# A change to a kernel

A Trainium2 kernel in raw Bass. Each change is traced through the code before it is run; then its result is given, and at the end why.

## The inputs

From the reference program:

~~~python
kernel_name = 'mk_adaln_ffn_d2_seqx_r4_0ea196'
~~~

The reference program's inputs, by name, type and shape:

~~~text
x: float32 [8, 512, 256]
itok_B_0_8: int32 [8]
itok_B_0_7: int32 [8]
L0_cond_W1: float32 [10, 256, 64]
L0_cond_b1: float32 [10, 64]
L0_cond_W2: float32 [10, 64, 256]
L0_cond_b2: float32 [10, 256]
L0_cond_gamma: float32 [10, 256]
L0_cond_beta: float32 [10, 256]
L0_ffn_W1: float32 [1024, 256]
L0_ffn_b1: float32 [1024]
L0_ffn_W2: float32 [256, 1024]
L0_ffn_b2: float32 [256]
L1_cond_weight: float32 [8, 256, 256]
L1_cond_bias: float32 [8, 256]
L1_ffn_w1: float32 [1024, 256]
L1_ffn_conv_w: float32 [1024, 1, 3]
L1_ffn_conv_b: float32 [1024]
L1_ffn_w2: float32 [256, 1024]
~~~

## The kernel

This version passes the check below. Parts that the changes do not touch are left out, as marked.

~~~python
from contextlib import ExitStack
import numpy as np
import concourse.bass as bass
from concourse import mybir
ALU = mybir.AluOpType
ACT = mybir.ActivationFunctionType
AX_X = mybir.AxisListType.X
F32 = mybir.dt.float32
F16 = mybir.dt.float16
BF16 = mybir.dt.bfloat16
I32 = mybir.dt.int32
U16 = mybir.dt.uint16
P = 128
OFFSET = 1536.0
ROUND = float(3 << 22) + 0x6600
QMAX = 127.0
INTEGER = float(3 << 22)
CODE = 128.0
UNIT = 2.0 ** -24
QEPS = 1e-5
LN_EPS = 1e-5
def build_program(nc, t):
    B, S, D = t["x"].shape
    H = t["w1a"].shape[1]
    A = t["cw1"].shape[2]
    L = t["cw1"].shape[0]
    NS = t["cwl1"].shape[0]
    KD = D // P
    KH = H // P
    TB = S // P
    HS = S // 2
    HH = H // 2
    PAIRS = B * TB // 2
    NW = float(H * D)
    assert TB == 4 and KD == 2 and KH == 8 and S == 512 and A == 64 and B % 2 == 0
    with ExitStack() as ctx:
        def sb(name, shape, dt=F32):
            return ctx.enter_context(nc.sbuf_tensor(name, shape, dt))
        def sem(name):
            return ctx.enter_context(nc.semaphore(name))
        def sems(name, n):
            return [sem(f"{name}{k}") for k in range(n)]
        def wait(eng, s, n):
            if isinstance(n, int) and n <= 0:
                return
            eng.wait_ge(s, n)
        psum = ctx.enter_context(nc.psum_tensor("banks", [P, 8, 512], F32))
        def bank(k, n=1):
            return psum[:, k, :] if n == 1 else psum[:, k:k + n, :]
        def bank16(k, dt):
            return psum[:, k, :].bitcast(dt)
# ... lines 52 to 120 left out
        BANK_AD, BANK_DN, BANK_QT, BANK_UP, BANK_GB = 0, 1, 2, 3, 7
        BANK_TOTAL = [BANK_UP + 3, BANK_UP + 3, BANK_AD, BANK_AD]
        def bank_hidden(b):
            return BANK_UP + 2 if b == 1 else BANK_AD
# ... lines 125 to 133 left out
        PAIR = TB // 2
# ... lines 135 to 197 left out
        def tokens(b):
            return xs[:, PAIR * b:PAIR * (b + 1), :, :].rearrange("p n a d -> p (n a) d")
# ... lines 200 to 221 left out
        def wide_bits(b, k):
            return b == B - 1 and k >= 2
        def silu_out(b, k):
            if wide_bits(b, k):
                return spare[:, 2 * (k - 2):2 * (k - 1), :].rearrange("p f s -> p (f s)")
            return g1[k % 2][:, :]
        def bank_c(b, k):
            return 3 if b == B - 1 and k % 2 == 1 else 5
        BANK_W = {(2, 0): 0, (2, 1): 7, (3, 0): 2, (3, 1): 5}
# ... lines 231 to 233 left out
        def bank_x(b):
            return 0
        def bank_y(b, k):
            if k == 1:
                return bank_x(b)
            return BANK_GB if b == 0 else 2
        BANK_U = [3, 4, 7]
        KT = KH // 2
# ... lines 242 to 281 left out
        def item(ap, n):
            return ap[bass.ds(n, 1)].squeeze(0)
        def on(op, b, *k):
            if 0 <= b < B:
                op(b, *k)
        def later(op, b):
            if b > 0:
                on(op, b)
        def once(s, at, op, *k):
            if s == at:
                op(*k)
        def tile(b, j):
            return TB * b + j + 1
        def pair(b, p):
            return PAIR * b + p + 1
        def before(sem_of, b, j, n):
            m = len(sem_of)
            return (sem_of[j - n], b + 1) if j >= n else (sem_of[j - n + m], b)
        def run(first, slot2, ending):
            first()
            for s in range(3, B + 1):
                slot2(s)
            ending()
# ... lines 305 to 326 left out
            def load_langs():
                sp.dma_start(langs[:, :], t["ids0"].to_broadcast([L, B])).then_inc(s_langs, 16)
            def load_affine():
                sp.dma_start(affine[:, 0, :], t["gamma"]).then_inc(s_ldgb, 16)
                sp.dma_start(affine[:, 1, :], t["beta"]).then_inc(s_ldgb, 16)
            def load_weights(n):
                sp.dma_start(raw[n].rearrange("p (k h) -> p k h", k=[KD, KH][n % 2]),
                             t[["w1a", "w2a", "w1b", "w2b"][n]].rearrange("(k p) h -> p k h", p=P)) \
                    .then_inc(s_raw[n], 16)
            def transpose1(b, j):
                sp.wait_ge(s_r1[j], b + 1)
                wait(sp, s_dn, tile(b - 1, j))
                sp.dma_start_transpose(q1T[j][:, :, :].bitcast(U16), r1[j][:, :]).then_inc(s_q1T[j], 16)
# ... lines 340 to 352 left out
            def store2(b, k):
                sp.wait_ge(p_o[k], b + 1)
                sp.dma_start(out_tiles[b, k], tokens(b)[:, k, :]).then_inc(p_st[k % 2], 16)
# ... lines 356 to 372 left out
            def load_ids():
                sp.dma_start(ids_sb[:, B:2 * B], t["ids1"]).then_inc(s_ids, 16)
            def load_table():
                sp.wait_ge(s_tabz, 1)
                for r in (32, 64, 96):
                    sp.dma_start(table32[r:r + NS, :], t["bl1"]).then_inc(s_ldtab, 16)
            def load_taps():
                sp.dma_start(taps[:, :, :], t["taps"].rearrange("(k p) j -> p k j", p=P)).then_inc(s_const, 16)
                sp.dma_start(convb[:, :], t["convb"]).then_inc(s_const, 16)
            def load_first_rows():
                sp.dma_start(xT[0][:, :, :], xT_tiles[0]).then_inc(s_ldT[0], 16)
# ... lines 384 to 397 left out
            def ending():
                store2(5, 3); store2(6, 0); store2(6, 1); store2(6, 2); store2(6, 3); store2(7, 0); store2(7, 1)
                store2(7, 2); store2(7, 3)
# ... lines 401 to 404 left out
        def _(act):
            def load_first_tokens(p):
                act.dma_start(tokens(0)[:, 2 * p:2 * p + 2, :], x_tiles[0][:, 2 * p:2 * p + 2, :]).then_inc(s_ldx0[p], 16)
            def load_identity():
                act.dma_start(id32[:, :], t["ident"]).then_inc(s_ldid, 16)
# ... lines 410 to 415 left out
            def load_bias2():
                act.dma_start(b2f[:, :], t["b2a"].to_broadcast([P, D])).then_inc(s_ldb2, 16)
            act.wait_ge(s_ones, 1)
            act.activation(tiny[:, :], ones[:, 0:1], ACT.Gelu)
            def scaled_weights(n):
                act.wait_ge(s_wsc, 2 * n + 2)
                act.activation(raw[n], raw[n], ACT.Copy, scale=iws[:, n:n + 1], bias=INTEGER).then_inc(s_wround, 1)
            def ternary(n):
                act.wait_ge(s_wclip, n)
                act.activation(tern[n][:, :], raw[n], ACT.Copy, bias=-INTEGER).then_inc(s_tern[n], 1)
            def identities():
                act.wait_ge(s_ldid, 16)
                act.activation(id16[:, :], id32[:, :], ACT.Copy)
                act.activation(idb[:, :], id32[:, :], ACT.Copy).then_inc(s_ident, 1)
            def weight_sum(n):
                act.wait_ge(s_raw[n], 16)
                wait(act, s_wsum, n)
                act.activation(junk, raw[n], ACT.Abs, accum_out=wsum[:, n:n + 1]).then_inc(s_wsum, 1)
            def bias_leading():
                act.wait_ge(s_wsc, 2)
                act.wait_ge(s_ldb1, 48)
                act.activation(bias9b[:, :], b1row[:, :], ACT.Copy, scale=iws[:, 0:1]).then_inc(s_b1, 1)
            def bias_scaled():
                act.wait_ge(s_b1, 1)
                act.activation(b1row[:, :], b1row[:, :], ACT.Copy, scale=iws[:, 0:1]).then_inc(s_b1, 1)
            def bias_middle():
                act.wait_ge(s_b1, 3)
                act.activation(bias9b[64:P, :], b1rest[64:P, :], ACT.Copy).then_inc(s_b1, 1)
            def load_rows(b):
                par = b % 2
                wait(act, s_hmm, b - 1)
                act.dma_start(xT[par][:, :, :], xT_tiles[b]).then_inc(s_ldT[par], 16)
            def load_tokens(b):
                par = b % 2
                wait(act, s_xx, pair(b - 2, 1))
                act.dma_start(tokens(b), x_tiles[b]).then_inc(s_ldx[par], 16)
# ... lines 452 to 460 left out
            def affine_columns():
                act.wait_ge(s_gbc, 1)
                act.activation(affineT[:, :, :], columns, ACT.Copy).then_inc(s_gbT, 1)
# ... lines 464 to 490 left out
            def round1(b, j):
                act.wait_ge(s_qs1, tile(b, j))
                wait(act, s_q1T[j], 16 * b)
                act.activation(r1[j][:, :], g1[j % 2][:, :], ACT.Copy, scale=qs1[j % 2][:, 0:1],
                               bias=CODE).then_inc(s_r1[j], 1)
            def dequant_down1(b, k):
                act.wait_ge(s_dn, tile(b, 2 + k))
                act.wait_ge(s_dq1, pair(b, 1))
                wait(act, s_x1[1], b)
                act.activation(down[:, k, :], bank(BANK_DN)[:, k * D:(k + 1) * D], ACT.Copy,
                               scale=dq1[1][:, k:k + 1]).then_inc(s_down, 1)
            def lead(b, k):
                act.wait_ge(p_xT[k], b + 1)
                wait(act, p_lin[k], b)
                act.activation(x2T[:, 2 * k:2 * k + 2, :, :].rearrange("p a k c -> p (a k c)"),
                               bank(bank_x(b)), ACT.Copy).then_inc(p_xTe[k], 1)
            def round_y(b, k):
                wait(act, p_yT, b)
                act.wait_ge(p_qsy, b + 1)
                for a in range(2):
                    ins = act.activation(ry[:, 2 * k + a, :], bank(bank_y(b, k))[:, a * D:(a + 1) * D], ACT.Copy,
                                         scale=qsy[:, 2 * k + a:2 * k + a + 1], bias=ROUND)
                ins.then_inc(p_ry[k], 1)
            def lead_q(b):
                act.wait_ge(p_yT, b + 1)
                wait(act, p_up, KH * (b - 1))
                act.activation(yT[b % 2][:, :, :], bank16(bank_y(b, 0), F16).rearrange("p (k s) -> p k s", k=KD),
                               ACT.Copy, bias=-OFFSET).then_inc(p_yTe, 1)
            def lead_scales(b):
                act.wait_ge(p_bc, b + 1)
                if b == 0:
                    act.wait_ge(s_zg, PAIRS)
                    act.wait_ge(s_ssq, PAIRS)
                wait(act, p_a, KH * (b - 1))
                act.activation(dqb[b % 2][:, :], bank(bank_x(b)), ACT.Copy).then_inc(p_bce, 1)
            def last_tap(b, f):
                g = KH * b + f
                act.wait_ge(p_a, g + 1)
                if g == 0:
                    act.wait_ge(s_const, 32)
                    act.wait_ge(p_pad, 1)
                act.activation(bank(BANK_U[g % 3]), apad[:, f, 2:S + 2], ACT.Copy,
                               scale=taps[:, f, 2:3]).then_inc(p_last, 1)
            def silu(b, k):
                act.wait_ge(p_cT[k], b + 1)
                if wide_bits(b, k):
                    act.wait_ge(p_cT[TB - 1], b)
                else:
                    if b == 0 and k < 2:
                        act.wait_ge(s_r1[k + 2], B)
                    wait(act, p_r2[(k + 2) % TB], b + 1 if k >= 2 else b)
                act.activation(silu_out(b, k), bank(bank_c(b, k), 2), ACT.Silu).then_inc(p_silu[k], 1)
            def round2(b, k):
                act.wait_ge(p_qs2[k], b + 1)
                if b == 0:
                    act.wait_ge(s_q1T[k], 16 * B)
                wait(act, p_q2T[k], 16 * b)
                act.activation(r2[k][:, :], silu_out(b, k), ACT.Copy, scale=qs2[k][:, 0:1],
                               bias=CODE).then_inc(p_r2[k], 1)
            def round_wide(k):
                act.wait_ge(p_qs2[k], B)
                act.activation(wide[k][:, 0:HH], silu_out(B - 1, k)[:, 0:HH], ACT.Copy, scale=qs2[k][:, 0:1],
                               bias=ROUND).then_inc(p_wide[0], 1)
            def untranspose_wide(k):
                act.wait_ge(p_wideT[0], k - 1)
                wait(act, p_dn[k], B - 1)
                act.activation(wideT[k][:, 0:KT, :].rearrange("p f c -> p (f c)"),
                               bank16(BANK_W[k, 0], F16)[:, 0:KT * P], ACT.Copy, bias=-OFFSET).then_inc(p_wideTe[0], 1)
            def dequant2(b, k):
                act.wait_ge(p_dn[k], b + 1)
                act.wait_ge(p_dq2, TB * b + k + 1)
                if b == 0:
                    act.wait_ge(s_x1[1], B)
                wait(act, p_o[k], b)
                act.activation(down[:, k // 2, :], bank(BANK_D2)[:, (k % 2) * D:(k % 2 + 1) * D], ACT.Copy,
                               scale=dq2[k][:, 0:1]).then_inc(p_part, 1)
            def slot2(s):
                on(last_tap, s - 1, 2)
                on(last_tap, s - 1, 3)
                on(silu, s - 2, 0)
                on(last_tap, s - 1, 4)
                on(round2, s - 3, 3)
                on(last_tap, s - 1, 5)
                on(silu, s - 2, 1)
                on(dequant2, s - 3, 1)
                on(round_y, s, 0)
                on(round_y, s, 1)
                on(last_tap, s - 1, 6)
                on(round2, s - 2, 0)
                on(lead_scales, s)
                on(last_tap, s - 1, 7)
                on(silu, s - 2, 2)
                on(lead_q, s)
                on(lead, s + 1, 0)
                on(round2, s - 2, 1)
                on(last_tap, s, 0)
                on(silu, s - 2, 3)
                on(dequant2, s - 3, 3)
                on(lead, s + 1, 1)
                on(last_tap, s, 1)
            def first():
                load_first_tokens(0); load_bias_rows(); load_identity(); load_first_tokens(1); adapter_hidden(0)
                load_bias2(); load_rows(1); identities(); weight_sum(0); load_tokens(1); squares(0, 0); load_rows(2)
                squares(0, 1); bias_leading(); affine_columns(); bias_scaled(); load_tokens(2); adapter_hidden(1)
                weight_sum(1); bias_middle(); squares(1, 0); round_z(0, 0); adapter_hidden(2); load_tokens(3)
                scaled_weights(1); untranspose_z(0, 0); round_z(0, 1); squares(1, 1); load_rows(3); gelu(0, 0)
                squares(2, 0); gelu(0, 1); load_rows(4); untranspose_z(0, 1); weight_sum(2); ternary(1); round_z(1, 0)
                gelu(0, 2); adapter_hidden(3); squares(2, 1); load_tokens(4); untranspose_z(1, 0); gelu(0, 3)
                scaled_weights(2); load_rows(5); gelu(1, 0); round_z(1, 1); weight_sum(3); gelu(1, 1)
                untranspose_z(1, 1); dequant_down1(0, 0); squares(3, 0); round_z(2, 0); squares(3, 1); gelu(1, 2)
                load_tokens(5); gelu(1, 3); adapter_hidden(4); untranspose_z(2, 0); round_z(2, 1); dequant_down1(0, 1)
                untranspose_z(2, 1); gelu(2, 0); squares(4, 0); gelu(2, 1); round_z(3, 0); load_rows(6)
                scaled_weights(3); adapter_hidden(5); squares(4, 1); gelu(2, 2); load_tokens(6); dequant_down1(1, 0)
                untranspose_z(3, 0); dequant_down1(1, 1); round_z(3, 1); gelu(2, 3); gelu(3, 0); untranspose_z(3, 1)
                squares(5, 0); load_rows(7); gelu(3, 1); round_z(4, 0); squares(5, 1); adapter_hidden(6); gelu(3, 2)
                dequant_down1(2, 0); ternary(2); dequant_down1(2, 1); gelu(3, 3); round_z(4, 1); load_tokens(7)
                untranspose_z(4, 0); ternary(3); squares(6, 0); gelu(4, 0); squares(6, 1); adapter_hidden(7)
                untranspose_z(4, 1); round_z(5, 0); gelu(4, 1); gelu(4, 2); dequant_down1(3, 0); untranspose_z(5, 0)
                round_z(5, 1); gelu(4, 3); dequant_down1(3, 1); round_z(6, 0); squares(7, 0); untranspose_z(5, 1)
                gelu(5, 0); gelu(5, 1); lead(0, 0); squares(7, 1); gelu(5, 2); untranspose_z(6, 0)
                dequant_down1(4, 0); round_z(6, 1); lead(0, 1); gelu(5, 3); untranspose_z(6, 1); gelu(6, 0)
                dequant_down1(4, 1); round_z(7, 0); gelu(6, 1); gelu(6, 2); untranspose_z(7, 0); gelu(6, 3)
                round_z(7, 1); dequant_down1(5, 0); gelu(7, 0); dequant_down1(5, 1); untranspose_z(7, 1); gelu(7, 1)
                round_y(0, 0); round_y(0, 1); gelu(7, 2); lead_scales(0); lead_q(0); lead(1, 0); last_tap(0, 0)
                last_tap(0, 1); last_tap(0, 2); lead(1, 1); dequant_down1(6, 0); last_tap(0, 3); last_tap(0, 4)
                last_tap(0, 5); round_y(1, 0); round_y(1, 1); gelu(7, 3); dequant_down1(6, 1); lead_scales(1)
                lead_q(1); last_tap(0, 6); lead(2, 0); last_tap(0, 7); last_tap(1, 0); last_tap(1, 1); lead(2, 1)
                last_tap(1, 2); last_tap(1, 3); silu(0, 0); round_y(2, 0); round_y(2, 1); last_tap(1, 4)
                last_tap(1, 5); silu(0, 1); lead_q(2); lead_scales(2); last_tap(1, 6); round2(0, 0); lead(3, 0)
                last_tap(1, 7); silu(0, 2); round2(0, 1); last_tap(2, 0); dequant_down1(7, 0); silu(0, 3)
                last_tap(2, 1); lead(3, 1); dequant_down1(7, 1)
            def ending():
                round2(6, 3); silu(7, 0); silu(7, 1); dequant2(6, 1); silu(7, 2); silu(7, 3); dequant2(6, 3)
                round_wide(2); untranspose_wide(2); round_wide(3); dequant2(7, 1); untranspose_wide(3); dequant2(7, 3)
            run(first, slot2, ending)
        @block.gpsimd
        def _(pool):
            pool.memset(ones[:, :], 1.0).then_inc(s_ones, 1)
            pool.iota(row_of[:, :], pattern=[[0, 1]], base=0, channel_multiplier=1,
                      allow_small_or_imprecise_dtypes=True).then_inc(s_rowof, 1)
            pool.memset(nhalf[:, :], -0.5).then_inc(s_ident, 1)
            pool.memset(uncode[:, :], -CODE * UNIT).then_inc(s_uncode, 1)
            pool.memset(b1row[:, :], 0.0).then_inc(s_b1z, 1)
            pool.memset(table32[:, :], 0.0).then_inc(s_tabz, 1)
            pool.memset(qc[:, :, :, :], 0.0)
            def clipped_weights(n):
                pool.wait_ge(s_wround, n)
                pool.tensor_scalar(raw[n], raw[n], INTEGER + 1.0, INTEGER - 1.0, ALU.min, ALU.max).then_inc(s_wclip, 1)
            def bias_rest():
                pool.wait_ge(s_b1, 2)
                pool.tensor_tensor(b1rest[0:P, :], b1row[0:P, :], bias9b[0:P, :], ALU.subtract).then_inc(s_b1, 1)
            def bias_table():
                pool.wait_ge(s_ldid, 16)
                pool.tensor_tensor(subjects[:, :], id32[:, 32:32 + NS], id32[:, 64:64 + NS], ALU.add).then_inc(s_subj, 1)
                pool.wait_ge(s_subj, 1)
                pool.tensor_tensor(subjects[:, :], subjects[:, :], id32[:, 96:96 + NS], ALU.add).then_inc(s_subj, 1)
                pool.wait_ge(s_ldtab, 48)
                pool.tensor_copy(table[:, :], table32[:, :]).then_inc(s_table, 1)
                pool.wait_ge(s_table, 1)
                pool.tensor_tensor(table_rest[64:P, :], table32[64:P, :], table[64:P, :], ALU.subtract).then_inc(s_table, 1)
                pool.wait_ge(s_table, 2)
                pool.tensor_copy(table[64:P, :], table_rest[64:P, :]).then_inc(s_table, 1)
                pool.wait_ge(s_table, 3)
                pool.tensor_tensor(table[96:P, :], table_rest[96:P, :], table[96:P, :], ALU.subtract).then_inc(s_table, 1)
                pool.wait_ge(s_table, 4)
            def negative_mean(b, p):
                pool.wait_ge(s_xx, pair(b, p))
                wait(pool, s_ssq, pair(b - 1, p))
                wait(pool, s_zg, pair(b - 1, p))
                pool.tensor_scalar(nmean[p][:, :], sums[p][:, :], -1.0 / D, 0.0, ALU.mult, ALU.add) \
                    .then_inc(s_nmean[p], 1)
            def inverse_deviation(b, p):
                pool.wait_ge(s_ssq, pair(b, p))
                wait(pool, s_z, pair(b - 1, p))
                pool.tensor_scalar(vare[p][:, :], ssq[p][:, :], 1.0 / D, LN_EPS, ALU.mult, ALU.add) \
                    .then_inc(s_vare, 1)
                pool.wait_ge(s_vare, pair(b, p))
                pool.tensor_tensor(rstd[p][:, :], vare[p][:, :], nhalf[:, :], ALU.pow).then_inc(s_rstd, 1)
            def residual(b, p):
                n = PAIR * b + p
                if b == 0:
                    pool.wait_ge(s_ldb2, 16)
                pool.wait_ge(s_xx, pair(b, p))
                pool.tensor_tensor(xs[:, n, :, :], xs[:, n, :, :],
                                   b2f[:, :].unsqueeze(1).to_broadcast([P, 2, D]), ALU.add).then_inc(s_xb, 1)
            def split_scales(b, p):
                wait(pool, s_zT, pair(b, p - 1))
                pool.wait_ge(s_qsz, pair(b, p))
                parts = [qc[:, :, 1:4, i] for i in range(3)]
                pool.tensor_copy(parts[0], qsz[p][:, :].unsqueeze(2).to_broadcast([P, 2, 3])).then_inc(s_split[0], 1)
                pool.wait_ge(s_split[0], pair(b, p))
                pool.tensor_tensor(qsr1[:, :], qsz[p][:, :], qc[:, :, 1, 0], ALU.subtract).then_inc(s_split[1], 1)
                pool.wait_ge(s_split[1], pair(b, p))
# ... lines 684 to 693 left out
            def round1(b, j):
                pool.wait_ge(s_qs1, tile(b, j))
                wait(pool, s_q1T[j], 16 * b)
                pool.tensor_scalar(r1[j][:, :], g1[j % 2][:, :], qs1[j % 2][:, 0:1], CODE, ALU.mult, ALU.add) \
                    .then_inc(s_r1[j], 1)
            def scale_of_down1(b, p):
                if b == 0:
                    pool.wait_ge(s_wsc, 3)
                pool.wait_ge(s_s1, tile(b, 2 * p + 1))
                if p == 0:
                    wait(pool, s_x1[0], 2 * b)
                else:
                    wait(pool, s_down, 2 * b)
                pool.tensor_scalar(dq1[p][:, :], s1[p][:, :], ws[:, 1:2], 1.0 / UNIT, ALU.mult, ALU.mult) \
                    .then_inc(s_dq1, 1)
            def add_down1(b):
                n = PAIR * b + 1
                pool.wait_ge(s_down, 2 * b + 2)
                pool.wait_ge(s_xb, pair(b, 1))
                pool.tensor_tensor(xs[:, n, :, :], xs[:, n, :, :], down[:, :, :], ALU.add).then_inc(s_x1[1], 1)
# ... lines 714 to 717 left out
                pool.tensor_tensor(colpart[:, :, :], w[:, 0:4, :], w[:, 4:8, :], ALU.add).then_inc(s_colpart, 1)
                pool.wait_ge(s_colpart, n)
                pool.tensor_tensor(colpart[:, 0:2, :], colpart[:, 0:2, :], colpart[:, 2:4, :], ALU.add) \
                    .then_inc(s_colpart, 1)
                pool.wait_ge(s_colpart, n + 1)
                pool.tensor_tensor(colsum[n][:, :], colpart[:, 0, :], colpart[:, 1, :], ALU.add).then_inc(s_colsum, 1)
            def spread_of_up(b):
                wait(pool, p_bc, b)
                pool.wait_ge(p_sy, b + 1)
                pool.tensor_scalar(dqy[:, :], sy[:, :], ws[:, 2:3], 0.0, ALU.mult, ALU.add).then_inc(p_dqy, 1)
            def scale_of_down(b, k):
                if k % 2 == 0:
                    wait(pool, p_o[k], b)
                else:
                    wait(pool, p_part, 2 * (b - 1) + k // 2 + 1)
                pool.wait_ge(p_s2, TB * b + k + 1)
                pool.tensor_scalar(dq2[k][:, :], s2[k][:, :], ws[:, 3:4], 1.0 if wide_bits(b, k) else 1.0 / UNIT,
                                   ALU.mult, ALU.mult) \
                    .then_inc(p_dq2, 1)
            def middle_tap(b, f):
                pool.wait_ge(p_a, KH * b + f + 1)
                if b == 0:
                    pool.wait_ge(s_const, 32)
                    pool.wait_ge(s_tern[3], 1)
                    pool.wait_ge(s_wsum, 4)
                wait(pool, p_sum, TB * b + f // 2 - 1)
                pool.tensor_scalar(mid[f // 2 % 2][:, f % 2, :], apad[:, f, 1:S + 1], taps[:, f, 1:2],
                                   convb[:, f:f + 1], ALU.mult, ALU.add).then_inc(p_mid, 1)
            def tap_sum(b, q):
                c = conv[b % 2]
                pool.wait_ge(p_first, KH * b + 2 * q + 2)
                pool.wait_ge(p_mid, KH * b + 2 * q + 2)
                pool.tensor_tensor(c[:, 2 * q:2 * q + 2, :], c[:, 2 * q:2 * q + 2, :],
                                   mid[q % 2][:, :, :], ALU.add).then_inc(p_sum, 1)
            def round2(b, k):
                pool.wait_ge(p_qs2[k], b + 1)
                if b == 0:
                    pool.wait_ge(s_q1T[k], 16 * B)
                wait(pool, p_q2T[k], 16 * b)
                pool.tensor_scalar(r2[k][:, :], silu_out(b, k), qs2[k][:, 0:1], CODE, ALU.mult, ALU.add) \
                    .then_inc(p_r2[k], 1)
            def round_wide(k):
                pool.wait_ge(p_qs2[k], B)
                pool.tensor_scalar(wide[k][:, HH:H], silu_out(B - 1, k)[:, HH:H], qs2[k][:, 0:1], ROUND, ALU.mult, ALU.add) \
                    .then_inc(p_wide[1], 1)
            def add2(b, k):
                pool.wait_ge(p_part, 2 * b + k // 2 + 1)
                pool.tensor_tensor(tokens(b)[:, k, :], tokens(b)[:, k, :], down[:, k // 2, :], ALU.add).then_inc(p_o[k], 1)
            def slot2(s):
                on(add2, s - 4, 3)
                on(middle_tap, s - 1, 2)
                on(tap_sum, s - 1, 0)
                on(middle_tap, s - 1, 3)
                on(spread_of_up, s)
                on(scale_of_down, s - 3, 3)
                on(middle_tap, s - 1, 4)
                on(tap_sum, s - 1, 1)
                on(middle_tap, s - 1, 5)
                on(middle_tap, s - 1, 6)
                on(middle_tap, s - 1, 7)
                on(tap_sum, s - 1, 2)
                on(tap_sum, s - 1, 3)
                on(round2, s - 2, 2)
                on(scale_of_down, s - 2, 0)
                on(middle_tap, s, 0)
                on(scale_of_down, s - 2, 1)
                on(add2, s - 3, 1)
                on(middle_tap, s, 1)
                on(scale_of_down, s - 2, 2)
            def first():
                negative_mean(0, 0); residual(0, 0); negative_mean(0, 1); inverse_deviation(0, 0); residual(0, 1)
                inverse_deviation(0, 1); bias_rest(); negative_mean(1, 0); residual(1, 0); scale_of_up1(0, 0)
                split_scales(0, 0); inverse_deviation(1, 0); negative_mean(1, 1); residual(1, 1); scale_of_up1(0, 1)
                split_scales(0, 1); clipped_weights(1); negative_mean(2, 0); residual(2, 0); inverse_deviation(1, 1)
                inverse_deviation(2, 0); scale_of_up1(1, 0); round1(0, 0); split_scales(1, 0); round1(0, 1)
                negative_mean(2, 1); scale_of_down1(0, 0); column_sums(1); round1(0, 2); split_scales(1, 1)
                negative_mean(3, 0); residual(2, 1); scale_of_down1(0, 1); round1(0, 3); scale_of_up1(1, 1)
                inverse_deviation(2, 1); clipped_weights(2); negative_mean(3, 1); round1(1, 0)
                inverse_deviation(3, 0); round1(1, 1); split_scales(2, 0); scale_of_down1(1, 0)
                inverse_deviation(3, 1); split_scales(2, 1); scale_of_up1(2, 0); scale_of_up1(2, 1); round1(1, 2)
                round1(1, 3); negative_mean(4, 0); residual(3, 0); scale_of_down1(1, 1); negative_mean(4, 1)
                split_scales(3, 0); inverse_deviation(4, 0); add_down1(0); scale_of_up1(3, 0); round1(2, 0)
                clipped_weights(3); round1(2, 1); inverse_deviation(4, 1); split_scales(3, 1); negative_mean(5, 0)
                round1(2, 2); add_down1(1); negative_mean(5, 1); round1(2, 3); scale_of_down1(2, 0)
                split_scales(4, 0); scale_of_up1(3, 1); round1(3, 0); scale_of_down1(2, 1); scale_of_up1(4, 0)
                inverse_deviation(5, 0); inverse_deviation(5, 1); scale_of_down1(3, 0); round1(3, 1); bias_table()
                round1(3, 2); negative_mean(6, 0); split_scales(4, 1); residual(3, 1); scale_of_up1(4, 1)
                negative_mean(6, 1); inverse_deviation(6, 0); round1(3, 3); residual(4, 0); split_scales(5, 0)
                round1(4, 0); scale_of_down1(3, 1); add_down1(2); scale_of_up1(5, 0); negative_mean(7, 0)
                round1(4, 1); split_scales(5, 1); scale_of_down1(4, 0); inverse_deviation(6, 1); round1(4, 2)
                split_scales(6, 0); negative_mean(7, 1); round1(4, 3); add_down1(3); scale_of_up1(5, 1)
                inverse_deviation(7, 0); round1(5, 0); inverse_deviation(7, 1); scale_of_down1(4, 1); round1(5, 1)
                scale_of_up1(6, 0); split_scales(6, 1); residual(4, 1); round1(5, 2); residual(5, 0); round1(5, 3)
                scale_of_down1(5, 0); scale_of_up1(6, 1); split_scales(7, 0); round1(6, 0); scale_of_up1(7, 0)
                residual(5, 1); round1(6, 1); add_down1(4); split_scales(7, 1); scale_of_down1(5, 1); residual(6, 0)
                round1(6, 2); scale_of_down1(6, 0); spread_of_up(0); scale_of_up1(7, 1); round1(6, 3); residual(6, 1)
                round1(7, 0); add_down1(5); column_sums(3); residual(7, 0); scale_of_down1(6, 1); round1(7, 1)
                middle_tap(0, 0); middle_tap(0, 1); middle_tap(0, 2); tap_sum(0, 0); middle_tap(0, 3)
                middle_tap(0, 4); spread_of_up(1); middle_tap(0, 5); round1(7, 2); scale_of_down1(7, 0); tap_sum(0, 1)
                tap_sum(0, 2); middle_tap(0, 6); middle_tap(0, 7); middle_tap(1, 0); tap_sum(0, 3); middle_tap(1, 1)
                round1(7, 3); spread_of_up(2); middle_tap(1, 2); middle_tap(1, 3); tap_sum(1, 0); scale_of_down1(7, 1)
                tap_sum(1, 1); scale_of_down(0, 0); middle_tap(1, 4); middle_tap(1, 5); middle_tap(1, 6); add_down1(6)
                tap_sum(1, 2); middle_tap(1, 7); scale_of_down(0, 1); tap_sum(1, 3); residual(7, 1); round2(0, 2)
                middle_tap(2, 0); scale_of_down(0, 2); add_down1(7); middle_tap(2, 1)
            def ending():
                add2(5, 3); scale_of_down(6, 3); round2(7, 0); add2(6, 1); round2(7, 1); scale_of_down(7, 0)
                scale_of_down(7, 1); round_wide(2); scale_of_down(7, 2); add2(6, 3); round_wide(3); add2(7, 1)
                scale_of_down(7, 3); add2(7, 3)
            run(first, slot2, ending)
        @block.vector
        def _(dve):
            dve.memset(hT[A:A + 1, :], 1.0).then_inc(s_hone, 1)
            def choose_languages():
                dve.wait_ge(s_langs, 16)
                dve.wait_ge(s_rowof, 1)
                dve.tensor_scalar(chosen[:, :], langs[:, :], row_of[:, 0:1], None, ALU.is_equal).then_inc(s_chosen, 1)
            def weight_scale(n):
                dve.wait_ge(s_wtot, n + 1)
                dve.tensor_scalar(ws[:, n:n + 1], psum[:, BANK_TOTAL[n], n:n + 1], 1.0 / NW, QEPS, ALU.mult, ALU.max) \
                    .then_inc(s_wsc, 1)
                dve.wait_ge(s_wsc, 2 * n + 1)
                dve.tensor_scalar(thr[:, n:n + 1], ws[:, n:n + 1], 0.5, None, ALU.mult)
                dve.tensor_scalar(nthr[:, n:n + 1], ws[:, n:n + 1], -0.5, None, ALU.mult)
                dve.reciprocal(iws[:, n:n + 1], ws[:, n:n + 1]).then_inc(s_wsc, 1)
            def ternary(n):
                dve.wait_ge(s_wsc, 2 * n + 2)
                dve.wait_ge(s_raw[n], 16)
                dve.tensor_scalar(lowb, raw[n], nthr[:, n:n + 1], None, ALU.is_lt).then_inc(s_low, 1)
                dve.wait_ge(s_low, n + 1)
                dve.scalar_tensor_tensor(out=tern[n][:, :], in0=raw[n], scalar=thr[:, n:n + 1],
                                         in1=lowb, op0=ALU.is_gt, op1=ALU.subtract).then_inc(s_tern[n], 1)
            def bias_last():
                dve.wait_ge(s_b1, 4)
                dve.tensor_tensor(bias9b[96:P, :], b1rest[96:P, :], bias9b[96:P, :], ALU.subtract).then_inc(s_b1, 1)
            def add_adapted(b, p):
                dve.wait_ge(s_admm, pair(b, p))
                if b == 0:
                    dve.wait_ge(s_ldx0[p], 16)
                else:
                    dve.wait_ge(s_ldx[b % 2], 16 * ((b + 1) // 2))
                wait(dve, s_zg, pair(b - 1, p))
                wait(dve, s_ssq, pair(b - 1, p))
                for k in range(2):
                    ins = dve.scalar_tensor_tensor(out=xx[p][:, k, :],
                                                   in0=bank(bank_adapted(b, p))[:, k * D:(k + 1) * D],
                                                   scalar=1.0, in1=xs[:, PAIR * b + p, k, :], op0=ALU.mult,
                                                   op1=ALU.add, accum_out=sums[p][:, k:k + 1])
                ins.then_inc(s_xx, 1)
            def centre(b, p):
                dve.wait_ge(s_nmean[p], b + 1)
                dve.wait_ge(s_gb, b + 1)
                wait(dve, s_z, pair(b, p - 1))
                for k in range(2):
                    ins = dve.scalar_tensor_tensor(out=zg[:, k, :], in0=xx[p][:, k, :], scalar=nmean[p][:, k:k + 1],
                                                   in1=gam, op0=ALU.add, op1=ALU.mult)
                ins.then_inc(s_zg, 1)
            def normalise(b, p):
                dve.wait_ge(s_zg, pair(b, p))
                dve.wait_ge(s_rstd, pair(b, p))
                wait(dve, s_rz, pair(b - 1, p))
                for k in range(2):
                    ins = dve.scalar_tensor_tensor(out=z[p][:, k, :], in0=zg[:, k, :], scalar=rstd[p][:, k:k + 1],
                                                   in1=bet, op0=ALU.mult, op1=ALU.add)
                ins.then_inc(s_z, 1)
            def absmax_z(b, p):
                dve.wait_ge(s_z, pair(b, p))
                dve.tensor_reduce(amz[p][:, :], z[p][:, :, :], AX_X, ALU.max, apply_absolute_value=True) \
                    .then_inc(s_amz, 1)
# ... lines 886 to 891 left out
            def inverse_z(b, p):
                dve.wait_ge(s_sz, pair(b, p))
                wait(dve, s_qc, pair(b - 1, p))
                wait(dve, s_rz, pair(b - 1, p))
                dve.reciprocal(qsz[p][:, :], sz[p][:, :]).then_inc(s_qsz, 1)
            def absmax1(b, j):
                dve.wait_ge(s_gelu, tile(b, j))
                dve.tensor_reduce(am1[j % 2][:, :], g1[j % 2][:, :], AX_X, ALU.max, apply_absolute_value=True) \
                    .then_inc(s_am1, 1)
# ... lines 901 to 905 left out
            def inverse1(b, j):
                dve.wait_ge(s_s1, tile(b, j))
                wait(dve, *before(s_r1, b, j, 2))
                dve.reciprocal(qs1[j % 2][:, :], s1[j // 2][:, j % 2:j % 2 + 1]).then_inc(s_qs1, 1)
            def final1(b, k):
                dve.wait_ge(s_dn, tile(b, k))
                dve.wait_ge(s_xb, pair(b, 0))
                dve.wait_ge(s_dq1, pair(b, 0))
                dve.scalar_tensor_tensor(out=xs[:, PAIR * b, k, :], in0=bank(BANK_DN)[:, k * D:(k + 1) * D],
                                         scalar=dq1[0][:, k:k + 1], in1=xs[:, PAIR * b, k, :],
                                         op0=ALU.mult, op1=ALU.add).then_inc(s_x1[0], 1)
            def pads():
                dve.wait_ge(s_const, 32)
                dve.memset(apad[:, :, 0:1], 0.0)
                dve.memset(apad[:, :, S + 1:S + 2], 0.0).then_inc(p_pad, 1)
            def absmax_y(b, k):
                dve.wait_ge(p_lin[k], b + 1)
                dve.tensor_reduce(amy[:, 2 * k:2 * k + 2], bank(bank_y(b, k)).rearrange("p (a d) -> p a d", a=2), AX_X,
                                  ALU.max, apply_absolute_value=True).then_inc(p_amy, 1)
            def scale_y(b):
                wait(dve, p_dqy, b)
                dve.wait_ge(p_amy, 2 * b + 2)
                for k in range(TB):
                    ins = dve.tensor_scalar(sy[:, k:k + 1], amy[:, k:k + 1], QEPS, 1.0 / QMAX, ALU.max, ALU.mult)
                ins.then_inc(p_sy, 1)
            def inverse_y(b):
                dve.wait_ge(p_sy, b + 1)
                wait(dve, p_ry[0], b)
                wait(dve, p_ry[1], b)
                dve.reciprocal(qsy[:, :], sy[:, :]).then_inc(p_qsy, 1)
            def dequant(b, f):
                dve.wait_ge(p_up, KH * b + f + 1)
                dve.wait_ge(p_bce, b + 1)
                wait(dve, p_mid, KH * (b - 1) + f + 1)
                dve.tensor_tensor(apad[:, f, 1:S + 1], bank(BANK_U[(KH * b + f) % 3]), dqb[b % 2][:, :], ALU.mult) \
                    .then_inc(p_a, 1)
            def first_tap(b, f):
                dve.wait_ge(p_last, KH * b + f + 1)
                dve.wait_ge(p_a, KH * b + f + 1)
                wait(dve, p_cT[TB - 1], b - 1)
                dve.scalar_tensor_tensor(out=conv[b % 2][:, f, :], in0=apad[:, f, 0:S],
                                         scalar=taps[:, f, 0:1], in1=bank(BANK_U[(KH * b + f) % 3]),
                                         op0=ALU.mult, op1=ALU.add).then_inc(p_first, 1)
            def absmax2(b, k):
                dve.wait_ge(p_silu[k], b + 1)
                dve.tensor_reduce(am2[k][:, :], silu_out(b, k), AX_X, ALU.max, apply_absolute_value=True) \
                    .then_inc(p_am2, 1)
            def scale2(b, k):
                n = TB * b + k + 1
                dve.wait_ge(p_am2, n)
                wait(dve, p_dq2, n - TB)
                dve.tensor_scalar(s2[k][:, :], am2[k][:, :], QEPS, 1.0 / QMAX, ALU.max, ALU.mult) \
                    .then_inc(p_s2, 1)
            def inverse2(b, k):
                dve.wait_ge(p_s2, TB * b + k + 1)
                wait(dve, p_r2[k], b)
                dve.reciprocal(qs2[k][:, :], s2[k][:, :]).then_inc(p_qs2[k], 1)
            def final2(b, k):
                dve.wait_ge(p_dn[k], b + 1)
                dve.wait_ge(p_dq2, TB * b + k + 1)
                dve.scalar_tensor_tensor(out=tokens(b)[:, k, :], in0=bank(BANK_D2)[:, (k % 2) * D:(k % 2 + 1) * D],
                                         scalar=dq2[k][:, 0:1], in1=tokens(b)[:, k, :],
                                         op0=ALU.mult, op1=ALU.add).then_inc(p_o[k], 1)
            def untranspose_wide(k):
                dve.wait_ge(p_wideT[1], k - 1)
                wait(dve, p_dn[k], B - 1)
                dve.tensor_scalar(wideT[k][:, KT:KH, :].rearrange("p f c -> p (f c)"),
                                  bank16(BANK_W[k, 1], F16)[:, 0:KT * P], OFFSET, None, ALU.subtract).then_inc(p_wideTe[1], 1)
            def slot2(s):
                on(inverse_y, s)
                on(scale2, s - 2, 0)
                on(first_tap, s - 1, 4)
                on(dequant, s - 1, 6)
                on(inverse2, s - 2, 0)
                on(absmax2, s - 2, 1)
                on(dequant, s - 1, 7)
                on(first_tap, s - 1, 5)
                on(scale2, s - 2, 1)
                on(final2, s - 3, 2)
                on(inverse2, s - 2, 1)
                on(first_tap, s - 1, 6)
                on(first_tap, s - 1, 7)
                on(absmax2, s - 2, 2)
                on(dequant, s, 0)
                on(dequant, s, 1)
                on(scale2, s - 2, 2)
                on(inverse2, s - 2, 2)
                on(dequant, s, 2)
                on(first_tap, s, 0)
                on(absmax2, s - 2, 3)
                on(dequant, s, 3)
                on(scale2, s - 2, 3)
                on(first_tap, s, 1)
                on(first_tap, s, 2)
                on(inverse2, s - 2, 3)
                on(first_tap, s, 3)
                on(dequant, s, 4)
                on(final2, s - 2, 0)
                on(absmax_y, s + 1, 0)
                on(absmax_y, s + 1, 1)
                on(dequant, s, 5)
                on(scale_y, s + 1)
                on(absmax2, s - 1, 0)
            def first():
                add_adapted(0, 0); choose_languages(); add_adapted(0, 1); weight_scale(0); ternary(0); centre(0, 0)
                normalise(0, 0); add_adapted(1, 0); absmax_z(0, 0); scale_z(0, 0); inverse_z(0, 0); centre(0, 1)
                weight_scale(1); add_adapted(1, 1); normalise(0, 1); absmax_z(0, 1); scale_z(0, 1); inverse_z(0, 1)
                bias_last(); centre(1, 0); add_adapted(2, 0); normalise(1, 0); absmax_z(1, 0); absmax1(0, 0)
                scale_z(1, 0); scale1(0, 0); centre(1, 1); inverse1(0, 0); inverse_z(1, 0); absmax1(0, 1)
                normalise(1, 1); scale1(0, 1); inverse1(0, 1); add_adapted(2, 1); centre(2, 0); weight_scale(2)
                absmax_z(1, 1); normalise(2, 0); absmax1(0, 2); scale1(0, 2); scale_z(1, 1); inverse_z(1, 1)
                absmax_z(2, 0); scale_z(2, 0); inverse1(0, 2); add_adapted(3, 0); centre(2, 1); absmax1(0, 3)
                scale1(0, 3); inverse1(0, 3); final1(0, 0); absmax1(1, 0); scale1(1, 0); final1(0, 1); inverse_z(2, 0)
                add_adapted(3, 1); normalise(2, 1); inverse1(1, 0); absmax_z(2, 1); absmax1(1, 1); centre(3, 0)
                scale1(1, 1); inverse1(1, 1); weight_scale(3); normalise(3, 0); scale_z(2, 1); absmax_z(3, 0)
                absmax1(1, 2); inverse_z(2, 1); absmax1(1, 3); pads(); centre(3, 1); scale1(1, 2); inverse1(1, 2)
                scale_z(3, 0); scale1(1, 3); inverse_z(3, 0); inverse1(1, 3); add_adapted(4, 0); normalise(3, 1)
                final1(1, 0); absmax_z(3, 1); add_adapted(4, 1); absmax1(2, 0); final1(1, 1); centre(4, 0)
                scale1(2, 0); inverse1(2, 0); absmax1(2, 1); normalise(4, 0); absmax_z(4, 0); scale_z(3, 1)
                scale_z(4, 0); scale1(2, 1); inverse_z(3, 1); inverse1(2, 1); add_adapted(5, 0); absmax1(2, 2)
                scale1(2, 2); centre(4, 1); inverse1(2, 2); add_adapted(5, 1); absmax1(2, 3); normalise(4, 1)
                scale1(2, 3); inverse1(2, 3); inverse_z(4, 0); absmax1(3, 0); scale1(3, 0); final1(2, 0)
                inverse1(3, 0); absmax_z(4, 1); absmax1(3, 1); scale_z(4, 1); final1(2, 1); scale1(3, 1)
                inverse1(3, 1); inverse_z(4, 1); centre(5, 0); absmax1(3, 2); normalise(5, 0); add_adapted(6, 0)
                scale1(3, 2); centre(5, 1); inverse1(3, 2); absmax_z(5, 0); absmax1(3, 3); final1(3, 0); scale_z(5, 0)
                normalise(5, 1); inverse_z(5, 0); scale1(3, 3); add_adapted(6, 1); inverse1(3, 3); absmax_z(5, 1)
                absmax1(4, 0); scale_z(5, 1); scale1(4, 0); final1(3, 1); inverse1(4, 0); centre(6, 0)
                normalise(6, 0); absmax1(4, 1); add_adapted(7, 0); absmax_z(6, 0); scale1(4, 1); inverse_z(5, 1)
                inverse1(4, 1); centre(6, 1); absmax1(4, 2); scale_z(6, 0); scale1(4, 2); inverse_z(6, 0)
                inverse1(4, 2); absmax1(4, 3); scale1(4, 3); normalise(6, 1); inverse1(4, 3); add_adapted(7, 1)
                final1(4, 0); centre(7, 0); absmax1(5, 0); absmax_z(6, 1); scale1(5, 0); scale_z(6, 1); inverse1(5, 0)
                absmax1(5, 1); inverse_z(6, 1); final1(4, 1); normalise(7, 0); scale1(5, 1); inverse1(5, 1)
                absmax1(5, 2); absmax_z(7, 0); scale1(5, 2); centre(7, 1); scale_z(7, 0); inverse1(5, 2)
                normalise(7, 1); absmax1(5, 3); scale1(5, 3); inverse1(5, 3); inverse_z(7, 0); absmax_z(7, 1)
                absmax1(6, 0); scale1(6, 0); inverse1(6, 0); absmax_y(0, 0); final1(5, 0); absmax1(6, 1)
                scale_z(7, 1); inverse_z(7, 1); scale1(6, 1); inverse1(6, 1); absmax1(6, 2); final1(5, 1)
                absmax_y(0, 1); scale_y(0); scale1(6, 2); inverse1(6, 2); absmax1(6, 3); scale1(6, 3); inverse_y(0)
                inverse1(6, 3); absmax1(7, 0); scale1(7, 0); inverse1(7, 0); final1(6, 0); absmax1(7, 1); final1(6, 1)
                absmax1(7, 2); dequant(0, 0); dequant(0, 1); scale1(7, 1); dequant(0, 2); inverse1(7, 1)
                first_tap(0, 0); first_tap(0, 1); first_tap(0, 2); dequant(0, 3); scale1(7, 2); dequant(0, 4)
                dequant(0, 5); first_tap(0, 3); inverse1(7, 2); absmax_y(1, 0); absmax_y(1, 1); scale_y(1)
                inverse_y(1); first_tap(0, 4); dequant(0, 6); first_tap(0, 5); absmax1(7, 3); dequant(0, 7)
                first_tap(0, 6); scale1(7, 3); dequant(1, 0); first_tap(0, 7); final1(7, 0); dequant(1, 1)
                first_tap(1, 0); absmax_y(2, 0); dequant(1, 2); first_tap(1, 1); inverse1(7, 3); dequant(1, 3)
                first_tap(1, 2); absmax_y(2, 1); dequant(1, 4); scale_y(2); inverse_y(2); dequant(1, 5)
                first_tap(1, 3); absmax2(0, 0); first_tap(1, 4); first_tap(1, 5); scale2(0, 0); inverse2(0, 0)
                dequant(1, 6); final1(7, 1); absmax2(0, 1); dequant(1, 7); scale2(0, 1); inverse2(0, 1)
                first_tap(1, 6); first_tap(1, 7); dequant(2, 0); dequant(2, 1); dequant(2, 2); absmax2(0, 2)
                first_tap(2, 0); first_tap(2, 1); absmax_y(3, 0); absmax2(0, 3); first_tap(2, 2); scale2(0, 2)
                inverse2(0, 2); dequant(2, 3); final2(0, 0); dequant(2, 4); first_tap(2, 3); scale2(0, 3)
                absmax_y(3, 1); inverse2(0, 3); scale_y(3); dequant(2, 5); absmax2(1, 0)
            def ending():
                scale2(7, 0); inverse2(7, 0); absmax2(7, 1); scale2(7, 1); inverse2(7, 1); final2(6, 2); absmax2(7, 2)
                scale2(7, 2); inverse2(7, 2); absmax2(7, 3); scale2(7, 3); final2(7, 0); inverse2(7, 3)
                untranspose_wide(2); final2(7, 2); untranspose_wide(3)
            run(first, slot2, ending)
        @block.tensor
        def _(pe):
            pe.wait_ge(s_ones, 1)
            pe.wait_ge(s_hone, 1)
            def keep_busy(i):
                for _ in range(14 if i == 0 else 2):
                    pe.matmul(bank(BANK_DN)[:, 0:P], ones[:, :], ones[:, :], start=True, stop=True)
            batches, totals = [], []
            def weight_total(n):
                pe.wait_ge(s_wsum, n + 1)
                wait(pe, s_wsc, 2 * n - 1)
                if n >= 2:
                    wait(pe, s_xx, pair(len(batches) - 1, 1))
                    totals.append(n)
                pe.matmul(psum[:, BANK_TOTAL[n], n:n + 1], ones[:, :], wsum[:, n:n + 1], start=True, stop=True) \
                    .then_inc(s_wtot, 1)
            def affine_columns():
                pe.wait_ge(s_ldgb, 32)
                pe.wait_ge(s_chosen, 1)
                for c in range(2 * KD):
                    ins = pe.matmul(columns[:, c, :], affine[:, c // KD, (c % KD) * P:(c % KD + 1) * P], chosen[:, :],
                                    start=True, stop=True)
                ins.then_inc(s_gbc, 1)
            def affine_rows(b):
                if b == 0:
                    pe.wait_ge(s_gbT, 1)
                    pe.wait_ge(s_ldid, 16)
                wait(pe, s_z, pair(b - 1, 1))
                for c in range(2 * KD):
                    ins = pe.transpose(bank(BANK_GB)[:, c * P:(c + 1) * P],
                                       affineT[:, c, b:b + 1].to_broadcast([P, P]), id32[:, :])
                ins.then_inc(s_gb, 1)
            def adapter_in(b):
                par = b % 2
                pe.wait_ge(s_ldT[par], 32 * (b // 2 + 1))
                if b == 2:
                    pe.wait_ge(s_xx, pair(1, 0))
                elif b > 2:
                    pe.wait_ge(s_xx, pair(b - 1, 1))
                if totals:
                    pe.wait_ge(s_wsc, 2 * totals[-1] + 1)
                batches.append(b)
                for k in range(KD):
                    for h in range(2):
                        ins = pe.matmul(bank(bank_hidden(b))[h * A:(h + 1) * A, 0:HS], cw1[par][:, k, :],
                                        xT[par][:, k, h * HS:(h + 1) * HS], start=(k == 0), stop=(k == KD - 1))
                ins.then_inc(s_hmm, 1)
            def adapter_out(b, p):
                par = b % 2
                pe.wait_ge(s_relu, b + 1)
                pe.wait_ge(s_ldw2[par], 32 * (b // 2 + 1))
                if b >= 2:
                    wait(pe, s_xx, pair(b, p - 1))
                for k in range(2):
                    c = (2 * p + k) * P
                    ins = pe.matmul(bank(bank_adapted(b, p))[:, k * D:(k + 1) * D], hT[:, c:c + P], cw2[par][:, :],
                                    start=True, stop=True)
                ins.then_inc(s_admm, 1)
# ... lines 1120 to 1293 left out
            def keep_busy2(i):
                for _ in range(2):
                    pe.matmul(bank(2)[:, 0:P], ones[:, :], ones[:, :], start=True, stop=True)
# ... lines 1297 to 1348 left out
            def ending():
                keep_busy2(0); down2(6, 1); keep_busy2(1); transpose_conv(7, 2); down2(6, 2); transpose_conv(7, 3)
                down2(6, 3); keep_busy2(2); keep_busy2(3); down2(7, 0); transpose_wide(2, 0); transpose_wide(2, 1)
                keep_busy2(4); down2(7, 1); keep_busy2(5); transpose_wide(3, 0); down2(7, 2); transpose_wide(3, 1)
                down2(7, 3)
            run(first, slot2, ending)
def kernel(x, itok_B_0_8, itok_B_0_7, L0_cond_W1, L0_cond_b1, L0_cond_W2, L0_cond_b2, L0_cond_gamma,
# ... lines 1356 to 1359 left out
    def lay(a):
        return np.ascontiguousarray(a)
    x = np.asarray(x)
    B, S, D = x.shape
# ... lines 1364 to 1388 left out
    for name, a in arrays.items():
        t[name] = nc.dram_tensor(f"in_{name}", a.shape, mybir.dt.from_np(a.dtype), kind="ExternalInput").ap()
    t["out"] = nc.dram_tensor("out_y", (B, S, D), F32, kind="ExternalOutput").ap()
# ... lines 1392 to 1395 left out
~~~

## The check

Each version is built for the chip and then run in the instruction-level simulator with its race detector on. The run must end, and the outputs must be finite and agree with the reference within bounds. A version can fail by a data race, a semaphore race, a deadlock, NaN or inf, wrong values, a read of memory that it has not written, or a refusal by the build. The simulator fills memory that was never written with NaN and refuses most reads of bytes that still belong to an earlier tile.

## Change 1, to the kernel above

~~~diff
--- before.py
+++ after.py
@@ -585,6 +585,7 @@
                 on(round2, s - 2, 1)
                 on(last_tap, s, 0)
                 on(silu, s - 2, 3)
+                on(round2, s - 2, 2)
                 on(dequant2, s - 3, 3)
                 on(lead, s + 1, 1)
                 on(last_tap, s, 1)
@@ -618,7 +619,7 @@
                 last_tap(1, 2); last_tap(1, 3); silu(0, 0); round_y(2, 0); round_y(2, 1); last_tap(1, 4)
                 last_tap(1, 5); silu(0, 1); lead_q(2); lead_scales(2); last_tap(1, 6); round2(0, 0); lead(3, 0)
                 last_tap(1, 7); silu(0, 2); round2(0, 1); last_tap(2, 0); dequant_down1(7, 0); silu(0, 3)
-                last_tap(2, 1); lead(3, 1); dequant_down1(7, 1)
+                last_tap(2, 1); round2(0, 2); lead(3, 1); dequant_down1(7, 1)
             def ending():
                 round2(6, 3); silu(7, 0); silu(7, 1); dequant2(6, 1); silu(7, 2); silu(7, 3); dequant2(6, 3)
                 round_wide(2); untranspose_wide(2); round_wide(3); dequant2(7, 1); untranspose_wide(3); dequant2(7, 3)
@@ -777,7 +778,6 @@
                 on(middle_tap, s - 1, 7)
                 on(tap_sum, s - 1, 2)
                 on(tap_sum, s - 1, 3)
-                on(round2, s - 2, 2)
                 on(scale_of_down, s - 2, 0)
                 on(middle_tap, s, 0)
                 on(scale_of_down, s - 2, 1)
@@ -817,7 +817,7 @@
                 tap_sum(0, 2); middle_tap(0, 6); middle_tap(0, 7); middle_tap(1, 0); tap_sum(0, 3); middle_tap(1, 1)
                 round1(7, 3); spread_of_up(2); middle_tap(1, 2); middle_tap(1, 3); tap_sum(1, 0); scale_of_down1(7, 1)
                 tap_sum(1, 1); scale_of_down(0, 0); middle_tap(1, 4); middle_tap(1, 5); middle_tap(1, 6); add_down1(6)
-                tap_sum(1, 2); middle_tap(1, 7); scale_of_down(0, 1); tap_sum(1, 3); residual(7, 1); round2(0, 2)
+                tap_sum(1, 2); middle_tap(1, 7); scale_of_down(0, 1); tap_sum(1, 3); residual(7, 1)
                 middle_tap(2, 0); scale_of_down(0, 2); add_down1(7); middle_tap(2, 1)
             def ending():
                 add2(5, 3); scale_of_down(6, 3); round2(7, 0); add2(6, 1); round2(7, 1); scale_of_down(7, 0)
~~~

### Trace

1. The diff, hunk by hunk.
   - Act `slot2`: adds `on(round2, s - 2, 2)` after `silu(s - 2, 3)`. It reads `silu_out(b, 2)` (`g1[0]`) and `qs2[2]`, writes `r2[2]`, waits on `p_qs2[2]` and `p_q2T[2]`, and increments `p_r2[2]`.
   - Act `first`: adds `round2(0, 2)` between `last_tap(2, 1)` and `lead(3, 1)`, with the extra b = 0 wait on `s_q1T[2]`.
   - Pool `slot2`: drops `on(round2, s - 2, 2)`.
   - Pool `first`: drops `round2(0, 2)` after `residual(7, 1)`.

2. Coverage. Act now runs `round2(b, 2)` for b = 0 in `first`, and slot s = 3..8 runs b = 1..6. For b = 7 the `ending` uses `round_wide(2)`, which the diff leaves alone. Pool no longer runs it for any b. So each b has one producer of `p_r2[2]`, and the increments stay single and in order.

3. Operand legality. Act's `round2` is `act.activation(r2[k][:, :], silu_out(b, k), ACT.Copy, scale=qs2[k][:, 0:1], bias=CODE)`, the form already used for k = 0, 1 and 3. The Trainium skill's ScalarE page gives `func(scale * in + bias)` with a per-partition scale, so the arithmetic matches Pool's mult then add of CODE. The engine and operands are legal.

4. Are the buffers still ordered? `silu(b + 1, 0)` rewrites `g1[0]` only after `p_r2[2]` reaches b + 1, through `wait(act, p_r2[(k + 2) % TB], ...)`. For `qs2[2]`, `inverse2(b, 2)` waits `p_r2[2]` at b, and `r2[2]` is held by `wait(act, p_q2T[k], 16 * b)`. These waits name a semaphore, not an engine, so the move keeps them. No race is visible here.

5. Waits removed from Pool: `p_qs2[2]`, `s_q1T[2]`, `p_q2T[2]`. Does a later Pool instruction lean on them? `scale_of_down(b, 2)` carries its own `p_s2` and `p_o[2]` waits, while `middle_tap` and `add_down1` carry theirs. Pool loses nothing printed that it needs.

6. A blocking wait has been added to the Act queue, so who releases it? In a middle slot, s = 5, Act's `round2(3, 2)` needs `inverse2(3, 2)`. On DVE that is preceded by `absmax2(3, 2)`, `dequant(5, 0)`, `dequant(5, 1)` and `scale2(3, 2)`. The Act work these need (`silu(3, 2)`, `lead_scales(5)`, `lead_q(5)`) is issued earlier in slot 5. `first_tap(5, 0)` comes after `inverse2(3, 2)`. Part of the path goes through `up` and the PE `slot2`, which are left out, so the middle trip is closed only as far as the printed lines go.

7. The `first` lists follow another order, so they are run by hand. DVE near the end: `dequant(2, 2); absmax2(0, 2)`, then `first_tap(2, 0); first_tap(2, 1); absmax_y(3, 0); absmax2(0, 3); first_tap(2, 2); scale2(0, 2)`, then `inverse2(0, 2)`. Here `first_tap(2, 2)` stands before the inverse that feeds `round2(0, 2)`.

8. What does `first_tap(2, 2)` need? `dve.wait_ge(p_last, KH * b + f + 1)` with b = 2, f = 2 is p_last >= 19. In the printed lines `p_last` is raised only by `last_tap`, once each. Act's `first` issues eight for b = 0, eight for b = 1, then `last_tap(2, 0)` and `last_tap(2, 1)`: 18. The nineteenth is `last_tap(2, 2)`, the first line of `slot2(3)`: `on(last_tap, s - 1, 2)`.

9. Does Act reach `slot2(3)`? Its list now reads `last_tap(2, 1); round2(0, 2); lead(3, 1); dequant_down1(7, 1)`. `round2(0, 2)` begins with `act.wait_ge(p_qs2[2], 1)`. The only increment of `p_qs2[2]` is in `inverse2(0, 2)`. DVE is stopped at `first_tap(2, 2)` with p_last at 18, before `scale2(0, 2)` and the inverse.

10. Could either queue pass its wait? Each engine has one in-order instruction stream, and the skill's PSUM page calls the ScalarE and VectorE queues strict FIFO. So Act waits for DVE's `inverse2(0, 2)`, and DVE waits for Act's `last_tap(2, 2)`, which is behind the waiting Act instruction. The cycle closes. Before the change, Pool held the `p_qs2[2]` wait, Act went on to `last_tap(2, 2)`, and `dequant(2, 2)` had already been issued to feed it.

11. Weighing. The buffer orders of step 4 hold, and no wrong value or refusal was found. The cycle Act `round2(0, 2)` → DVE `inverse2(0, 2)` behind `first_tap(2, 2)` → Act `last_tap(2, 2)` does not depend on timing or on any left-out PE line. The forecast is a deadlock at the end of `first`, with p_last at 18 and p_qs2[2] at 0.

Verdict before the run: it deadlocks (chance of passing: 2 in 100).

### Result

The version deadlocked.

~~~text
DeadlockException: Deadlock detected!
simulate(): machine quiescent with 6 timeline(s) still parked — deadlock:
  Core 0: DVE waits for ACT, ACT waits for DVE.
  Core 0: DVE is stuck at I-3662 (EventSemaphore, just before kernel.py:946): p_last (Sem211) is 18 and must be >= 19. ACT I-1269 (Activation, kernel.py:532) would add 1, but comes 6 instructions after I-1259, where ACT is stuck; 45 more instructions would add to it.
  Core 0: ACT is stuck at I-1259 (EventSemaphore, just before kernel.py:548): p_qs22 (Sem227) is 0 and must be >= 1. DVE I-3667 (Reciprocal, kernel.py:962) would add 1, but comes 3 instructions after I-3662, where DVE is stuck; 7 more instructions would add to it.
  Core 0: SP is stuck at I-468 (EventSemaphore, just before kernel.py:352): p_r22 (Sem231) is 0 and must be >= 1. ACT I-1260 (Activation, kernel.py:548) would add 1, but comes 1 instruction after I-1259, where ACT is stuck; 6 more instructions would add to it.
  Core 0: PE is stuck at I-5753 (EventSemaphore, just before kernel.py:1275): s_down (Sem177) is 15 and must be >= 16. ACT I-1267 (Activation, kernel.py:500) would add 1, but comes 5 instructions after I-1259, where ACT is stuck.
  Core 0: PL is stuck at I-2362 (TensorScalarPtr, kernel.py:735): p_s2 (Sem224) is 2 and must be >= 3. DVE I-3665 (TensorScalarPtr, kernel.py:957) would add 1, but comes 2 instructions after I-3662, where DVE is stuck; 29 more instructions would add to it.
~~~

## Trying a fix

Step 10 of the trace found it: ACT's I-1259 is `round2(0, 2)` at p_qs22 0, DVE's I-3662 is `first_tap(2, 2)` at p_last 18 of 19. `inverse2(0, 2)` must precede that tap; reordering DVE's `first` supplies this and keeps the move to Act.

~~~diff
--- before.py
+++ after.py
@@ -1052,6 +1052,6 @@
                 dequant(1, 6); final1(7, 1); absmax2(0, 1); dequant(1, 7); scale2(0, 1); inverse2(0, 1)
                 first_tap(1, 6); first_tap(1, 7); dequant(2, 0); dequant(2, 1); dequant(2, 2); absmax2(0, 2)
-                first_tap(2, 0); first_tap(2, 1); absmax_y(3, 0); absmax2(0, 3); first_tap(2, 2); scale2(0, 2)
-                inverse2(0, 2); dequant(2, 3); final2(0, 0); dequant(2, 4); first_tap(2, 3); scale2(0, 3)
+                first_tap(2, 0); first_tap(2, 1); absmax_y(3, 0); absmax2(0, 3); scale2(0, 2); inverse2(0, 2)
+                first_tap(2, 2); dequant(2, 3); final2(0, 0); dequant(2, 4); first_tap(2, 3); scale2(0, 3)
                 absmax_y(3, 1); inverse2(0, 3); scale_y(3); dequant(2, 5); absmax2(1, 0)
             def ending():
~~~

DVE had already passed `absmax2(0, 3)`, so `scale2(0, 2)` and `inverse2(0, 2)` now run with p_last at 18 and release Act. Counts and buffer orders stay. In `slot2`, `inverse2` already precedes `first_tap(s, 0)`. The remaining risk is a cycle there through left-out PE lines: `dequant(s, 1)` needs an up product that might wait for `lead(s + 1, 1)`, now behind `round2`. That is judged unlikely. Chance of passing: 84 in 100.

The patched version passed the check.

The run confirms that one reordering in DVE's `first` breaks the cycle with every hunk of the change kept; it was not run on a chip. This cures the fault; `first_tap(2, 2)` now stands behind two more DVE instructions, `scale2(0, 2)` and `inverse2(0, 2)`. The forecast's cycle through left-out PE lines, a guess, did not occur. "must precede that tap" holds only for the changed Act order: `round2(0, 2)` after `last_tap(2, 2)` would also break this cycle.

## Why change 1 failed

The deciding rule follows from each engine's in-order stream: an engine's queue cannot pass a wait that only later work of its own would release, directly or through another engine. The Trainium skill's PSUM page calls the ScalarE and VectorE queues strict FIFO, so a chip would hang too (not run). Before the change Pool held the wait of `round2(0, 2)`, and none of Act's taps stood behind it in that queue.

The trace in hindsight. Steps 7 to 10 decided it. Steps 2 and 9 each hold a false sentence. Step 2 gives each b one producer of `p_r2[2]`, but b = 7 has none, since `round_wide` raises `p_wide`; the message counts one instruction and 6 more. Step 9 calls `inverse2(0, 2)` the only increment of `p_qs2[2]`, but `inverse2(b, 2)` raises it for every b, and the message counts 7 more instructions. They all come later on DVE, so the cycle stands. Step 6 closed the middle trip only so far, since `up` and the PE `slot2` are left out; the patched version, which keeps Act's `round2` in `slot2`, shows that those slots run in the simulator. It likewise leaves the buffer orders of step 4 without a reported race there.

To carry over. When a waiting instruction moves to another in-order engine, find its releaser in the queue that holds it and check, in the hand-written start and end lists as well as the steady slot, that nothing ahead of that releaser waits, directly or through another engine, for work now behind the moved instruction.
